# A change to a kernel

A Trainium2 kernel in raw Bass. Each change is traced through the code before it is run; then its result is given, and at the end why.

## The inputs

From the reference program:

~~~python
kernel_name = 'mk_adaln_d2_jaxref_r8_1da97c'
~~~

The reference program's inputs, by name, type and shape:

~~~text
L0_attn_x: float32 [8, 256, 128]
L0_attn_Wq: float32 [128, 128]
L0_attn_bq: float32 [128]
L0_attn_Wk: float32 [128, 128]
L0_attn_bk: float32 [128]
L0_attn_Wv: float32 [128, 128]
L0_attn_bv: float32 [128]
L0_attn_Wo: float32 [128, 128]
L0_attn_bo: float32 [128]
L0_ffn_router_w: float32 [16, 128]
L0_ffn_gate_up_proj: float32 [16, 128, 256]
L0_ffn_down_proj: float32 [16, 128, 128]
L0_ffn_shared_gate_w: float32 [512, 128]
L0_ffn_shared_up_w: float32 [512, 128]
L0_ffn_shared_down_w: float32 [128, 512]
L0_c: float32 [8, 128]
L0_wmod: float32 [128, 768]
L1_attn_W_Q: float32 [128, 128]
L1_attn_W_K: float32 [128, 128]
L1_attn_W_V: float32 [128, 128]
L1_attn_W_O: float32 [128, 128]
L1_ffn_w_gate: float32 [352, 128]
L1_ffn_w_up: float32 [352, 128]
L1_ffn_w_down: float32 [128, 352]
L1_c: float32 [8, 128]
L1_wmod: float32 [128, 768]
~~~

## The kernel

This version passes the check below. Parts that the changes do not touch are left out, as marked.

~~~python
from contextlib import ExitStack
import concourse.bass as bass
from concourse import mybir
ALU = mybir.AluOpType
ACT = mybir.ActivationFunctionType
AX_X = mybir.AxisListType.X
F32 = mybir.dt.float32
BF16 = mybir.dt.bfloat16
I32 = mybir.dt.int32
U32 = mybir.dt.uint32
ds = bass.ds
P = 128
NB, SEQ = 8, 256
TPB = SEQ // P
NT = NB * TPB
TOK = NB * SEQ
H, DH = 16, 8
HH = H // 2
NPART = 3
STACK = NPART * NPART * DH
# ... lines 21 to 23 left out
BLK = 32
NBLK = SEQ // BLK
# ... lines 26 to 28 left out
SCALE = float(DH) ** -0.5
# ... lines 30 to 37 left out
QB = 16
# ... lines 39 to 41 left out
VW = H * (DH + 1)
MAGIC = 1.5 * 2.0 ** 23
SA, CA, GA, SB, CB, GB = range(6)
def build(nc, x_in, ct_in, wmod_in, wattn0_in, bcol_in, brow_in, wattn1_in, router_in, wsh_in, wshd_in,
          wgu_in, wdn_in, ffn_up_in, ffn_down_in, out):
    with ExitStack() as ctx:
# ... lines 48 to 51 left out
        x = sb("x", [P, NT, P])
        hT = sb("hT", [P, TOK])
        h = sb("h", [P, NT, P])
# ... lines 55 to 57 left out
        wattn = [sb(f"wattn{i}", [P, 4, P]) for i in range(2)]
# ... lines 59 to 65 left out
        stats = sb("stats", [P, NT, 6])
        lnt = sb("lnt", [P, 8, NT])
        xn = sb("xn", [P, 2, TPB, P])
        half = sb("half", [P, NT])
# ... lines 70 to 86 left out
        ps = ctx.enter_context(nc.psum_tensor("ps", [P, 8, 512], F32))
# ... lines 88 to 91 left out
        q_dram = nc.dram_tensor("q_parts", (NB, NPART, DH, H, SEQ), BF16).ap()
        k_dram = nc.dram_tensor("k_parts", (NB, NPART, DH, H, SEQ), BF16).ap()
# ... lines 94 to 104 left out
        v_nat = r.take(NT * P).rearrange("p (t e) -> p t e", t=NT)
# ... lines 106 to 109 left out
        oT = r.take(TPB * P)
# ... lines 111 to 114 left out
        den = r.take(16)
        minus1 = r.take(H * SEQ // 2, BF16)
        masks = r.take(1024, BF16)
        r = Region()
        h_scaled = r.take(NT * P).rearrange("p (t e) -> p t e", t=NT)
        gathered = h_scaled
        shared = r.take(NT * P).rearrange("p (t e) -> p t e", t=NT)
        pos_i = r.take(NT, I32)
# ... lines 123 to 130 left out
        sh_silu = [r.take(512) for _ in range(2)]
        et = lambda dt=F32: r.take(E * NT, dt).rearrange("p (e t) -> p e t", e=E)
# ... lines 133 to 140 left out
        top, low, score, pos = (r.take(NT) for _ in range(4))
# ... lines 142 to 155 left out
        vexp = r.take(NB * NBLK * VW).rearrange("p (n c) -> p n c", c=VW)
        wqk_hd = r.take(2 * P).rearrange("p (s c) -> p s c", s=2)
        head_of = r.take(16)
        kmask, vmask4 = r.take(4), r.take(4)
# ... lines 160 to 167 left out
        def sems(prefix, names="", **start):
            named = made.setdefault(prefix, {n: sem(f"{prefix}_{n}") for n in names.split()})
            return {**named, **{n + "0": start.get(n, 0) for n in named}}
        s_in = sems("in", "x ct wmod wmod1 attn bias")
# ... lines 172 to 175 left out
        mod = [sems(f"mod{i}", "col_mm col_read col_done bc_mm bc_read") for i in range(2)]
        LN_HALVES = NT // LN_UNROLL
        ln = [sems("ln", "stat fold root xn xn_free bank_free")]
        for i, xn_end in ((1, NT), (2, 2 * NT + LN_HALVES), (3, 3 * NT + LN_HALVES)):
            ln.append(sems("ln", stat=NT * i, fold=7 * i, root=i, xn=xn_end, xn_free=(NB + 2) * ((i + 1) // 2),
# ... lines 181 to 204 left out
        def pe_mod(pe, L):
# ... lines 206 to 208 left out
            for b in range(NB):
                if b >= 2:
                    pe.wait_ge(m["bc_read"], b - 1)
                for n, kind in enumerate((GA, SB, CB)):
                    mm = pe.matmul(ps_nat[b % 2][:, n * P:(n + 1) * P], modc[:, L, kind, b:b + 1].to_broadcast([P, P]),
                                   ident[:], start=True, stop=True)
                mm.then_inc(m["bc_mm"], 1)
        def pe_mod_gb(pe, L):
            m = mod[L]
            for g in range(2):
                pe.wait_ge(m["bc_read"], NB - 1 + g)
                for b in range(4):
                    mm = pe.matmul(ps_nat[g][:, b * P:(b + 1) * P],
                                   modc[:, L, GB, 4 * g + b:4 * g + b + 1].to_broadcast([P, P]), ident[:],
# ... lines 223 to 230 left out
        def act_mod_gb(act, L):
            m = mod[L]
            if L:
                act.wait_ge(moe["added"], 5)
# ... lines 235 to 241 left out
        def dve_ln_stats(dve, s):
            with dve.Fori(0, NT // LN_UNROLL) as i:
# ... lines 244 to 246 left out
        def dve_ln_fold(dve, s):
            dve.wait_ge(s["stat"], s["stat0"] + NT)
# ... lines 249 to 297 left out
        def pe_project_qk(pe, s, L, k_src, i):
            if i == 0:
                pe.sem_inc(s["qk_free"], 4)
            for turn in range(2):
                c = 2 * i + turn
                pe.wait_ge(s["qk_free"], s["qk_free0"] + 4 * i + 2 * turn + 2)
                for side, src in ((0, hT), (1, k_src)):
                    pe.matmul(ps_t[turn][:, side * 512:side * 512 + 512], wattn[L][:, side, :],
# ... lines 306 to 365 left out
        def pe_project_v(pe, s, L, src):
            for t in range(NT):
                mm = pe.matmul(V_BANKS[t // 4][:, t % 4 * P:(t % 4 + 1) * P], src[:, t * P:(t + 1) * P],
                               wattn[L][:, 2, :], start=True, stop=True)
                if t % 4 == 3:
                    mm.then_inc(s["v_mm"], 1)
        def dve_v_out(dve, s, L):
            for g in range(NT // 4):
                dve.wait_ge(s["v_mm"], s["v_mm0"] + g + 1)
                dst = v_nat[:, 4 * g:4 * g + 4, :]
                src = V_BANKS[g].rearrange("p (t e) -> p t e", t=4)
                if L == 0:
                    dve.tensor_tensor(dst, src, brow[:, 0, :].unsqueeze(1).to_broadcast([P, 4, P]),
# ... lines 379 to 381 left out
        class Att:
            def __init__(self, L):
# ... lines 384 to 389 left out
                self.s = sems("att", "qk_free qk_mm full_free part_free part0 part1 rest1 v_mm v_read "
                                  "nat_mm nat_read max_hi max_lo t_mm exp pv o_read misc_mm misc_read den "
                                  "y_added v_aug v_zero rows_zero consts")
                for n in ("stored", "stack", "rows"):
                    made["att"][n] = [[sem(f"att_{n}{i}{j}") for j in range(2)] for i in range(2)]
                self.s = sems("att", stored=(0, 0))
# ... lines 396 to 422 left out
        att[1].s = sems("att", qk_free=12, qk_mm=8, full_free=12, part_free=12, part0=8, part1=8, rest1=8, v_mm=4,
                         v_read=4, nat_mm=att[0].nat * NB, nat_read=att[0].nat * NB, max_hi=2 * NB, max_lo=2 * NB,
                         t_mm=att[0].slots * NB, exp=att[0].slots * NB, pv=att[0].slots * NB, o_read=2 * NB,
                         misc_mm=6 * NB + 1, misc_read=6 * NB, den=2 * NB, y_added=NB + 1, v_aug=NB, v_zero=4, rows_zero=5,
                         consts=64, stack=64 * NB // 2, rows=16 * NB // 2, stored=(64, 64))
# ... lines 428 to 441 left out
        def pe_scores(pe, a, b, p, k, u):
# ... lines 443 to 446 left out
            if not isinstance(g, int) or g >= 2:
                pe.wait_ge(s["exp"], s["exp0"] + g - 1)
# ... lines 449 to 453 left out
            mm.then_inc(s["t_mm"], 1)
        def pe_values(pe, a, b, p, u):
            s = a.s
            pe.wait_ge(s["exp"], s["exp0"] + a.slots * b + u + 1)
# ... lines 458 to 468 left out
            mm.then_inc(s["pv"], 1)
# ... lines 470 to 493 left out
        def pe_out(pe, a, b):
            s = a.s
            pe.wait_ge(s["misc_read"], s["misc_read0"] + a.misc(b, "wo"))
            for qt in range(TPB):
                mm = pe.matmul(ps_m[:, qt * P:(qt + 1) * P], oT[:, qt * P:(qt + 1) * P], wattn[a.L][:, 3, :],
# ... lines 499 to 526 left out
        def pe_attention(pe, a):
            pe.sem_inc(a.s["misc_mm"], 1)
            pe.wait_ge(a.s["consts"], a.s["consts0"] + 16 * (4 if a.L == 0 else 8))
# ... lines 530 to 572 left out
        def dve_normalise(dve, a, b, hf):
# ... lines 574 to 581 left out
            dn = den.rearrange("p (t g) -> p t g", t=TPB)
            dve.reciprocal(dn, m[:, :, :, DH]).then_inc(s["den"], 1)
            dve.wait_ge(s["den"], s["den0"] + g + 1)
            dve.tensor_tensor(o_nat[:, :, hf * 64:hf * 64 + 64].rearrange("p t (g c) -> p t g c", c=DH),
                              m[:, :, :, 0:DH], dn.unsqueeze(3).to_broadcast([P, TPB, 8, DH]),
                              ALU.mult).then_inc(s["misc_read"], 1)
        def dve_gate(dve, a, b):
# ... lines 589 to 592 left out
            g = bc[:, ds(b, 1), 0, :].to_broadcast([P, TPB, P])
# ... lines 594 to 644 left out
        def act_exp(act, a, b, u):
            s = a.s
            g = a.slots * b + u
            act.wait_ge(s["t_mm"], s["t_mm0"] + g + 1)
            if not isinstance(g, int) or g >= 2:
                act.wait_ge(s["pv"], s["pv0"] + g - 1)
            act.activation(prob[u % 2], ps_t[u % 2], ACT.Exp, scale=SCALE).then_inc(s["exp"], 1)
        def act_o_out(act, a, b, hf):
            s = a.s
            act.wait_ge(s["pv"], s["pv0"] + a.slots * b + (hf + 1) * a.hs)
# ... lines 655 to 657 left out
        def act_oT_out(act, a, b):
# ... lines 659 to 662 left out
            act.activation(oT, ps_m[:, 0:TPB * P], ACT.Copy).then_inc(s["misc_read"], 1)
# ... lines 664 to 681 left out
        def pool_v_aug(pool, a, b, p):
            s = a.s
            if not isinstance(b, int) or b >= 2:
                pool.wait_ge(s["pv"], s["pv0"] + a.slots * (b - 1))
            pool.tensor_copy(v_aug[p][:, :, :, 0:DH],
                             v_nat[:, ds(TPB * b, TPB), :].rearrange("p t (h d) -> p t h d", d=DH))\
# ... lines 688 to 693 left out
        def pool_output_bias(pool):
            pool.wait_ge(mod[0]["bc_read"], NB + 2)
            pool.wait_ge(s_in["bias"], 32)
            pool.wait_ge(ln[0]["xn"], NT)
            pool.tensor_tensor(h[:, 0:NB, :], bc[:, :, 0, :], brow[:, 1, :].unsqueeze(1).to_broadcast([P, NB, P]),
# ... lines 699 to 701 left out
            pool.tensor_tensor(xb, xb, h[:, 0:NB, :].unsqueeze(2).to_broadcast([P, NB, TPB, P]),
                               op=ALU.add).then_inc(s_bo, 1)
            pool.wait_ge(s_bo, 2)
        def pool_attention(pool, a):
            s = a.s
            pool.wait_ge(s["v_read"], s["v_read0"] + NT // 4)
# ... lines 708 to 719 left out
        def zero_stacks(eng, a):
            s = a.s
            if a.L:
                eng.wait_ge(moe["expert"], 1)
                eng.wait_ge(moe["sh_out"], 5)
# ... lines 725 to 727 left out
        def pad_values(eng, a):
            s = a.s
            for p in range(2):
                eng.memset(v_aug[p][:, :, :, DH + 1:32], 0.0).then_inc(s["v_zero"], 1)
                eng.memset(v_aug[p][:, :, :, DH:DH + 1], 1.0).then_inc(s["v_zero"], 1)
        def pool_constants(pool, a):
# ... lines 734 to 738 left out
            if a.L == 1:
                kmask, qmask = mask_rows()
                pool.memset(kmask, 0.0).then_inc(s["rows_zero"], 1)
# ... lines 742 to 744 left out
                pool.affine_select(out=kmask, in_=kmask, compare_op=ALU.not_equal, fill=1.0, base=0,
# ... lines 746 to 748 left out
        def mask_rows():
            v = [masks[0:BPT, i * 512:(i + 1) * 512].rearrange("p (g b n) -> p g b n", g=4, b=BPT)
                 for i in range(2)]
            return v
        def sp_constants(sp, a):
            s = a.s
            sp.wait_ge(s["rows_zero"], s["rows_zero0"] + (5 if a.L == 0 else 9))
            for p in range(2):
                for g in range(2):
                    sp.dma_start(stack_k[p][ROW_MAX:ROW_MAX + 2, g * HH:(g + 1) * HH, :],
                                 minus1[0:2, :].rearrange("p (h t) -> p h t", h=HH)).then_inc(s["consts"], 16)
                if a.L == 1:
                    for n, st in enumerate((stack_k, stack_q)):
                        src = masks[0:BPT, n * 512:(n + 1) * 512].rearrange("p (g t) -> p g t", t=P)
                        dst = st[p][ROW_MASK:ROW_MASK + BPT].rearrange("p h t -> p (h t)")
                        sp.dma_start(dst.rearrange("p (a n) -> p a n", n=512),
                                     src.rearrange("p g t -> p (g t)").unsqueeze(1).to_broadcast([BPT, 8, 512]))\
                            .then_inc(s["consts"], 16)
        def sp_stack(sp, a, b, p, hf):
            s = a.s
            if not isinstance(b, int) or b >= 2:
                sp.wait_ge(s["t_mm"], s["t_mm0"] + a.slots * (b - 2) + (hf + 1) * a.hs)
            heads = slice(HH * hf, HH * hf + HH)
            q_rows = q_dram[ds(b, 1), :, :, heads, :].rearrange("a i d h t -> a (i d) (h t)")
            sp.dma_start(stack_q[p][0:STACK, heads, :], q_rows.to_broadcast([NPART, NPART * DH, HH * SEQ]))\
              .then_inc(s["stack"][hf][p], 16)
            for j in range(NPART):
                k_rows = k_dram[ds(b, 1), j, :, heads, :].rearrange("a d h t -> a d (h t)")
                sp.dma_start(stack_k[p][j * NPART * DH:(j + 1) * NPART * DH, heads, :],
                             k_rows.to_broadcast([NPART, DH, HH * SEQ])).then_inc(s["stack"][hf][p], 16)
# ... lines 779 to 791 left out
        def sp_attention(sp, a):
            s = a.s
            sp_iteration(sp, a, 0, 0)
            if a.L == 0:
                sp.dma_start(w_gu, wgu_in).then_inc(moe["weights"], 16)
# ... lines 797 to 800 left out
            if a.L == 0:
                sp.dma_start(w_dn, wdn_in).then_inc(moe["weights"], 16)
                sp.dma_start(wmod[:, 1], wmod_in[:, 1]).then_inc(s_in["wmod1"], 16)
                sp.wait_ge(moe["zero"], 1)
                for q in range(8):
                    sp.dma_start(slot_dram[q * 512:(q + 1) * 512, :].rearrange("(p a) e -> p (a e)", p=P), zeros[:])\
                        .then_inc(moe["zeroed"], 16)
            sp_iteration(sp, a, NB - 2, 0, tail=True)
            sp_iteration(sp, a, NB - 1, 1, last=True, tail=True)
        moe = sems("moe", "zero zeroed weights consts h_ready hT_bank hT logit_mm router onehot count_mm "
                   "pos expert score scaled scattered up_mm up_read sh_silu sh_act down_mm sh_out "
                   "tA_mm slot_T gu_mm silu act tB_mm ex_T y_mm y added")
        moe["slot_in"] = [sem(f"moe_slot_in{p}") for p in range(4)]
        moe["y_stored"] = [sem(f"moe_y_stored{p}") for p in range(2)]
        moe["gathered"] = [sem(f"moe_gathered{p}") for p in range(2)]
        def dve_ln_half(dve, s, ready, i):
# ... lines 817 to 823 left out
            spread = lambda kind: bc[:, ds(nb * i, nb), kind, :].unsqueeze(2).to_broadcast([P, nb, TPB, P])
# ... lines 825 to 828 left out
        def pe_h_transpose(pe, part_):
            for t in range(LN_UNROLL * part_, LN_UNROLL * (part_ + 1)):
                if t % LN_UNROLL == 0:
                    pe.wait_ge(moe["h_ready"], t // LN_UNROLL + 1)
                if t % 4 == 0 and t >= 8:
                    pe.wait_ge(moe["hT"], t // 4 - 1)
                tr = pe.transpose(ps_nat[t // 4 % 2][:, t % 4 * P:(t % 4 + 1) * P], h[:, t, :], ident[:])
                if t % 4 == 3:
                    tr.then_inc(moe["hT_bank"], 1)
        def act_hT_out(act, part_):
            for g in (2 * part_, 2 * part_ + 1):
                act.wait_ge(moe["hT_bank"], g + 1)
                act.activation(hT[:, g * 512:(g + 1) * 512], ps_nat[g % 2], ACT.Copy).then_inc(moe["hT"], 1)
        def pool_moe_constants(pool):
            m = moe
            pool.memset(ones, 1.0).then_inc(m["consts"], 1)
            pool.memset(tri, 1.0).then_inc(m["consts"], 1)
            pool.memset(not_first, 1.0).then_inc(m["consts"], 1)
            pool.memset(ones_e, 1.0).then_inc(m["consts"], 1)
            pool.iota(tile_no_i, pattern=[[1, CAP], [0, E]], base=0, channel_multiplier=0).then_inc(m["consts"], 1)
            pool.iota(expert[:, 0:E], pattern=[[-1, E]], base=E, channel_multiplier=0).then_inc(m["consts"], 1)
            pool.wait_ge(m["consts"], 6)
            pool.affine_select(out=tri, in_=tri, compare_op=ALU.is_ge, fill=0.0, base=-1,
                               pattern=[[1, P]], channel_multiplier=-1).then_inc(m["consts"], 1)
            pool.memset(not_first[:, :, 0:1], 0.0).then_inc(m["consts"], 1)
            pool.tensor_copy(tile_no, tile_no_i).then_inc(m["consts"], 1)
            pool.tensor_copy(by_low, expert[:, 0:E]).then_inc(m["consts"], 1)
        MOE_CONSTS = 10
        def pe_router(pe):
            pe.wait_ge(moe["hT"], 4)
            for t in range(NT):
                mm = pe.matmul(ps_nat[0][:, t * E:(t + 1) * E], hT[:, t * P:(t + 1) * P], w_router,
                               start=True, stop=True)
            mm.then_inc(moe["logit_mm"], 1)
        def dve_pick(dve):
            m, te = moe, lambda a: a.rearrange("p e t -> p t e")
            dve.wait_ge(m["logit_mm"], 1)
            dve.tensor_copy(te(logit), ps_nat[0][:, 0:NT * E].rearrange("p (t e) -> p t e", t=NT)).then_inc(m["router"], 1)
# ... lines 867 to 869 left out
            dve.tensor_tensor(is_top, logit, top.unsqueeze(1).to_broadcast([P, E, NT]), ALU.is_equal).then_inc(m["router"], 1)
            dve.wait_ge(m["router"], 3)
            dve.wait_ge(m["consts"], MOE_CONSTS)
            weight = by_low.unsqueeze(2).to_broadcast([P, E, NT])
# ... lines 874 to 877 left out
            dve.tensor_tensor(onehot, weight, low.unsqueeze(1).to_broadcast([P, E, NT]), ALU.is_equal).then_inc(m["router"], 1)
            dve.wait_ge(m["router"], 6)
            dve.tensor_copy(onehotb, onehot).then_inc(m["onehot"], 1)
        def act_score(act):
            act.wait_ge(moe["router"], 2)
            act.activation(score, top, ACT.Sigmoid).then_inc(moe["score"], 1)
        def pe_count(pe):
            pe.wait_ge(moe["onehot"], 1)
            flat = onehotb.rearrange("p e t -> p (e t)")
            pe.matmul(ps_nat[1][:, 0:E * NT], tri, flat, start=True, stop=True)
            pe.matmul(ps_nat[1][:, 256:256 + E * NT], ones, flat, start=True, stop=True).then_inc(moe["count_mm"], 1)
        def dve_scale(dve):
            m = moe
            dve.wait_ge(m["score"], 1)
            dve.tensor_tensor(h_scaled, h[:], score.unsqueeze(2).to_broadcast([P, NT, P]), ALU.mult).then_inc(m["scaled"], 1)
        def dve_slots(dve):
            m = moe
# ... lines 895 to 904 left out
            step(dve.tensor_scalar(part_tiles, upto[:, :, NT - 1], 1.0 / P, (P - 1.0) / P - 0.5 + 0.5 / P,
# ... lines 906 to 912 left out
            step(dve.tensor_tensor(slot_of, rank_in, start_slot.unsqueeze(2).to_broadcast([P, E, NT]), ALU.add))
# ... lines 914 to 916 left out
            step(dve.tensor_tensor(past, end.unsqueeze(1).to_broadcast([P, CAP, E]), tile_no, ALU.is_le))
# ... lines 918 to 920 left out
        def pool_scatter(pool):
            m = moe
# ... lines 923 to 925 left out
            for t in range(NT):
                pool.indirect_dma_start(slot_dram, bass.IndirectOffsetOnAxis(ap=pos_i[:, t:t + 1], axis=0),
                                        h_scaled[:, t, :], None).then_inc(m["scattered"], 16)
        def pool_gather(pool):
            m = moe
            for p in range(2):
                pool.wait_ge(m["y_stored"][p], 16 * NGROUP // 2)
            for t in range(NT):
                pool.indirect_dma_start(gathered[:, t, :], None, y_dram,
                                        bass.IndirectOffsetOnAxis(ap=pos_i[:, t:t + 1], axis=0)).then_inc(m["gathered"][2 * t // NT], 16)
        def dve_moe_add(dve):
            m = moe
            by_batch = lambda a: a.rearrange("p (b t) e -> p b t e", t=TPB)
            gb = bc[:, :, 3, :].unsqueeze(2).to_broadcast([P, NB, TPB, P])
            dve.wait_ge(m["sh_out"], 5)
            dve.tensor_tensor(by_batch(shared), by_batch(shared), gb, ALU.mult).then_inc(m["added"], 1)
            dve.wait_ge(m["added"], 1)
            dve.tensor_tensor(x[:], x[:], shared, ALU.add).then_inc(m["added"], 1)
            for i in range(2):
                dve.wait_ge(m["gathered"][i], 16 * NT // 2)
                half_ = slice(i * NT // 2, (i + 1) * NT // 2)
                g = by_batch(gathered[:, half_, :])
                dve.tensor_tensor(g, g, gb[:, i * NB // 2:(i + 1) * NB // 2], ALU.mult).then_inc(m["added"], 1)
                dve.wait_ge(m["added"], 2 * i + 3)
                dve.tensor_tensor(x[:, half_, :], x[:, half_, :], gathered[:, half_, :], ALU.add).then_inc(m["added"], 1)
            dve.wait_ge(m["added"], 6)
        def pe_shared(pe):
            m = moe
            pe.sem_inc(m["up_read"], 2)
            pe.sem_inc(m["down_mm"], 1)
            def down(c, f):
                pe.wait_ge(m["sh_act"], 4 * c + f + 1)
# ... lines 958 to 962 left out
                mm.then_inc(m["down_mm"], 1)
            def chunk(c):
                for f in range(FT):
# ... lines 966 to 969 left out
                    mm.then_inc(m["up_mm"], 1)
# ... lines 971 to 983 left out
        def act_shared(act):
            m = moe
            def chunk(c):
                for f in range(FT):
                    act.wait_ge(m["up_mm"], 4 * c + f + 1)
                    act.activation(sh_silu[f % 2], ps_t[f % 2][:, 0:512], ACT.Silu).then_inc(m["sh_silu"], 1)
# ... lines 990 to 995 left out
        def dve_shared(dve):
            m = moe
            def chunk(c):
                for f in range(FT):
                    dve.wait_ge(m["sh_silu"], 4 * c + f + 1)
                    dve.wait_ge(m["down_mm"], 4 * c + 1)
                    dve.tensor_tensor(shT[f], sh_silu[f % 2], ps_t[f % 2][:, 512:1024], ALU.mult).then_inc(m["sh_act"], 1)
                    dve.wait_ge(m["sh_act"], 4 * c + f + 1)
                    dve.sem_inc(m["up_read"], 1)
                dve.wait_ge(m["down_mm"], 4 * c + 5)
# ... lines 1006 to 1043 left out
        def sp_experts(sp):
            m = moe
# ... lines 1046 to 1056 left out
            sp.wait_ge(m["scattered"], 16 * NT)
            staged(sp, [(0, load), (6, store)], NGROUP, 4, 2)
        def pe_experts(pe):
            m = moe
# ... lines 1061 to 1089 left out
                mm.then_inc(m["tB_mm"], 1)
            def down(t):
                p = t.buf(2)
                w = weights_of(w_dn, t)
                pe.wait_ge(m["ex_T"], t.i + 1)
                if t.reuses(2):
                    pe.wait_ge(m["y"], t.i - 1)
                for k in range(GT):
                    mm = pe.matmul(Y_BANK[p][:, k, :], ex_T[p][:, k, :], w[k], start=True, stop=True)
                mm.then_inc(m["y_mm"], 1)
            pe.wait_ge(m["expert"], 1)
            pe.wait_ge(m["sh_out"], 5)
            pe.wait_ge(m["up_read"], 18)
            staged(pe, [(0, t_in), (1, gate_up), (2, t_act), (3, down)], NGROUP, 4, 2)
        def act_experts(act):
            m = moe
            def silu(t):
                act.wait_ge(m["gu_mm"], t.i + 1)
                act.activation(ex_silu[t.buf(2)], G_BANK[t.buf(2)][:, :, 0:F], ACT.Silu).then_inc(m["silu"], 1)
            def act_T(t):
                act.wait_ge(m["tB_mm"], t.i + 1)
                if t.reuses(2):
                    act.wait_ge(m["y_mm"], t.i - 1)
                act.activation(ex_T[t.buf(2)], B_BANK[t.buf(2)], ACT.Copy).then_inc(m["ex_T"], 1)
            staged(act, [(1, silu), (2, act_T)], NGROUP, 2, 3)
        def dve_experts(dve):
            m = moe
            def slot(t):
                dve.wait_ge(m["tA_mm"], t.i + 1)
                if t.reuses(2):
                    dve.wait_ge(m["gu_mm"], t.i - 1)
                dve.tensor_copy(slot_T[t.buf(2)], A_BANK[t.buf(2)]).then_inc(m["slot_T"], 1)
            def gated(t):
                p = t.buf(2)
                dve.wait_ge(m["silu"], t.i + 1)
                if t.reuses(2):
                    dve.wait_ge(m["tB_mm"], t.i - 1)
                dve.tensor_tensor(ex_act[p], ex_silu[p], G_BANK[p][:, :, F:2 * F], ALU.mult).then_inc(m["act"], 1)
            def result(t):
                dve.wait_ge(m["y_mm"], t.i + 1)
                dve.tensor_copy(ex_y[:, ds(t.i, 1), :, :].rearrange("p g t e -> p (g t) e"), Y_BANK[t.buf(2)])\
                   .then_inc(m["y"], 1)
            staged(dve, [(0, slot), (4, result), (1, gated)], NGROUP, 2, 3)
        sel = sems("sel", "sum mm read score picked copied")
        sums = stats[:].rearrange("p t s -> p (t s)")[:, 0:NB * NBLK]
        pooled = sb("pooled", [P, 2, NB, NBLK])
        block_score = sb("block_score", [NBLK, NBLK])
        best8 = sb("best8", [NBLK, 8])
        best_at = sb("best_at", [NBLK, 8], U32)
        h_sel = h[:].rearrange("p t e -> p (t e)")
        def dve_block_sums(dve):
            dve.wait_ge(ln[2]["bank_free"], ln[2]["bank_free0"] + NB + 2)
            dve.tensor_reduce(sums, hT[:].rearrange("p (n k) -> p n k", k=BLK), AX_X, ALU.add).then_inc(sel["sum"], 1)
        def pe_block_qk(pe):
            pe.wait_ge(sel["sum"], 1)
            pe.wait_ge(mod[1]["col_read"], 1)
            for side in range(2):
                mm = pe.matmul(ps_m[:, side * 64:side * 64 + 64], wattn[1][:, side, :], sums, start=True, stop=True)
            mm.then_inc(sel["mm"], 1)
            pe.wait_ge(sel["read"], 1)
            for b in range(NB):
                mm = pe.matmul(ps_m[0:NBLK, 256:256 + NBLK], pooled[:, 0, b, :], pooled[:, 1, b, :],
                               start=b == 0, stop=b == NB - 1)
            mm.then_inc(sel["mm"], 1)
        def dve_select(dve):
            dve.wait_ge(sel["mm"], 1)
            dve.tensor_copy(pooled[:].rearrange("p a b n -> p (a b n)"), ps_m[:, 0:128]).then_inc(sel["read"], 1)
            dve.wait_ge(sel["mm"], 2)
            dve.tensor_copy(block_score[:], ps_m[0:NBLK, 256:256 + NBLK]).then_inc(sel["score"], 1)
            dve.wait_ge(sel["score"], 1)
            dve.max(best8[:], block_score[:]).then_inc(sel["score"], 1)
            dve.wait_ge(sel["score"], 2)
            dve.max_index(best_at[:], best8[:], block_score[:]).then_inc(sel["picked"], 1)
            dve.wait_ge(sel["picked"], 1)
            dve.tensor_scalar(best_at[:], best_at[:], NBLK - 1, None, ALU.min).then_inc(sel["picked"], 1)
            dve.wait_ge(sel["picked"], 2)
            blocks = lambda a: a.rearrange("p (b i n) -> p b i n", b=NB, i=NBLK)
            for i in range(NBLK):
                best = nc.values_load(best_at[i:i + 1, 0:1], engines=[mybir.EngineType.DVE], min_val=0, max_val=NBLK - 1,
                                      skip_runtime_bounds_check_because="the line above bounds it")
# ... lines 1170 to 1177 stand in the diff
        B_KV, B_MISC = ps[:, 6, :], ps[:, 7, :]
        def pool_blocks_constants(pool):
            m = blk
            spread = head_of.rearrange("p (h r) -> p h r", r=4)
            pool.memset(head_of, 1.0).then_inc(m["consts"], 1)
            pool.memset(vmask4, 1.0).then_inc(m["consts"], 1)
            pool.wait_ge(m["consts"], 2)
            pool.affine_select(out=spread, in_=spread, compare_op=ALU.is_ge, fill=0.0, base=0,
                               pattern=[[-DH, 4], [-32, 4]], channel_multiplier=1).then_inc(m["consts"], 1)
            pool.affine_select(out=vmask4, in_=vmask4, compare_op=ALU.is_ge, fill=0.0, base=0,
                               pattern=[[-32, 4]], channel_multiplier=1).then_inc(m["consts"], 1)
            pool.wait_ge(m["consts"], 4)
            pool.affine_select(out=spread, in_=spread, compare_op=ALU.is_ge, fill=0.0, base=DH - 1,
                               pattern=[[DH, 4], [32, 4]], channel_multiplier=-1).then_inc(m["consts"], 1)
            pool.affine_select(out=vmask4, in_=vmask4, compare_op=ALU.is_ge, fill=0.0, base=31,
# ... lines 1193 to 1204 stand in the diff
                pe.matmul(ps[:, c, :], wqk_hd[:, 0, :], hT[:, c * 512:(c + 1) * 512], start=True, stop=True)\
                  .then_inc(m["q_mm"], 1)
            def keys(c):
                if c:
                    pe.wait_ge(m["v_exp"], 4 * c)
                pe.matmul(B_KV, wqk_hd[:, 1, :], h_sel[:, c * 512:(c + 1) * 512], start=True, stop=True)\
                  .then_inc(m["k_mm"], 1)
            def values(t):
                if t % 4 == 0:
                    pe.wait_ge(m["k_exp"], 4 * (t // 4) + 4)
                else:
                    pe.wait_ge(m["v_exp"], t)
                for i in range(BPT):
                    at = t * P + i * BLK
                    for a in range(4):
                        mm = pe.matmul(B_KV[32 * a:32 * a + 32, i * P:(i + 1) * P], h_sel[:, at:at + BLK],
                                       wattn[1][:, 2, :], start=True, stop=True)
                mm.then_inc(m["v_mm"], 1)
            def scores(b):
# ... lines 1224 to 1230 stand in the diff
                        for r_ in range(4):
                            rows = slice(32 * r_, 32 * r_ + 32)
                            mm = pe.matmul(B_SC[r_][32 * i:32 * i + 32, t * P:(t + 1) * P],
# ... lines 1234 to 1240 stand in the diff
                    mm = pe.transpose(B_T[:, u * P:(u + 1) * P], b_prob[b % 2][:, u * P:(u + 1) * P], ident[:])
                mm.then_inc(m["t_mm"], 1)
            def weighted(b):
                pe.wait_ge(m["pT"], b + 1)
                pe.wait_ge(m["v_exp"], 2 * b + 2)
                if b:
                    pe.wait_ge(m["gated"], b)
                for t in range(TPB):
                    for r_ in range(4):
                        for i in range(BPT):
                            n = (b * TPB + t) * BPT + i
                            at = (r_ * TPB + t) * P + 32 * i
                            mm = pe.matmul(B_MISC[32 * i:32 * i + 32, t * VW + 36 * r_:t * VW + 36 * r_ + 36],
                                           b_pT[b % 2][:, at:at + 32], vexp[:, n, 36 * r_:36 * r_ + 36],
# ... lines 1255 to 1261 stand in the diff
            def project(b):
                pe.wait_ge(m["oT"], b + 1)
                for t in range(TPB):
# ... lines 1265 to 1274 stand in the diff
            values(1)
            for s in range(NB + 3):
                if 0 <= s - 1 < NB:
                    prob_T(s - 1)
                if 0 <= s - 3 < NB:
                    out_T(s - 3)
                if s < NB:
                    scores(s)
                if 0 <= s - 3 < NB:
                    project(s - 3)
                if s + 1 < NB:
                    if s % 2 == 0 and s // 2 + 1 < 4:
                        for t in (2 * s + 2, 2 * s + 3):
                            values(t)
                        keys(s // 2 + 1)
                    else:
                        for t in (2 * s + 2, 2 * s + 3):
                            values(t)
                if 0 <= s - 2 < NB:
                    weighted(s - 2)
        def act_blocks(act):
            m = blk
            def queries(c):
                act.wait_ge(m["q_mm"], c + 1)
                act.activation(qT[:, c * 512:(c + 1) * 512], ps[:, c, :], ACT.Copy).then_inc(m["q_sb"], 1)
            def keys(c):
                act.wait_ge(m["k_mm"], c + 1)
                for a in range(4):
# ... lines 1303 to 1309 stand in the diff
                if b >= 2:
                    act.wait_ge(m["pv"], b - 1)
                act.activation(b_pT[b % 2], B_T, ACT.Copy).then_inc(m["pT"], 1)
# ... lines 1313 to 1319 stand in the diff
            act.wait_ge(m["kmask"], 1)
            keys(0)
            for s in range(NB + 3):
                if 0 <= s - 1 < NB:
                    prob_T(s - 1)
                if 0 <= s - 3 < NB:
                    out_T(s - 3)
                if s % 2 == 0 and s // 2 + 1 < 4:
                    keys(s // 2 + 1)
                if s < NB:
                    exp(s)
        def dve_blocks(dve):
            m = blk
            def values(t):
                dve.wait_ge(m["v_mm"], t + 1)
                dst = vexp[:, t * BPT:(t + 1) * BPT, :].rearrange("p n (h c) -> p n h c", c=DH + 1)[:, :, :, 0:DH]
                dve.tensor_tensor(dst, B_KV.rearrange("p (n h d) -> p n h d", n=BPT, d=DH),
                                  vmask.rearrange("p (h d) -> p h d", d=DH).unsqueeze(1).to_broadcast([P, BPT, H, DH]),
# ... lines 1338 to 1344 stand in the diff
                if b >= 2:
                    dve.wait_ge(m["t_mm"], b - 1)
                dve.tensor_tensor(b_prob[p].rearrange("p (r g k) -> p r g k", r=4, k=BLK), B_ALL,
                                  mx_.unsqueeze(3).to_broadcast([P, 4, TPB * 4, BLK]), ALU.subtract).then_inc(m["sub"], 1)
            def normalise(b):
                p = b % 2
# ... lines 1351 to 1364 stand in the diff
                                  B_MISC[:, 0:TPB * P].rearrange("p (t e) -> p t e", t=TPB),
                                  bc[:, b:b + 1, 0, :].to_broadcast([P, TPB, P]), ALU.mult).then_inc(m["gated"], 1)
            def next_stats(b):
                dve.wait_ge(m["added"], b + 1)
                for k in range(TPB):
# ... lines 1370 to 1376 stand in the diff
                if s < NB:
                    softmax(s)
                if s + 1 < NB:
                    values(2 * s + 2)
                    values(2 * s + 3)
                if 0 <= s - 3 < NB:
                    gate(s - 3)
                if 0 <= s - 2 < NB:
                    normalise(s - 2)
                if 0 <= s - 4 < NB:
                    next_stats(s - 4)
        def pool_blocks(pool):
            m = blk
            for b in range(NB):
                pool.wait_ge(m["gated"], b + 1)
                xs = x[:, b * TPB:(b + 1) * TPB, :]
                pool.tensor_tensor(xs, xs, b_y[b % 2].rearrange("p (t e) -> p t e", t=TPB), op=ALU.add)\
                    .then_inc(m["added"], 1)
        ffn = sems("ffn", "loaded q_step w_rounded h_rounded a_rounded wq wT_mm wT h_ready aq_step hq tA_mm xT gu_mm silu act aq tB_mm aT down y added")
        s_out = sem("out_stored")
        wuT = wmod[:, 0, :, :].rearrange("p k e -> p (k e)")[:, 0:2 * W1]
        wdT = wattn[0][:, 0:3, :]
        r = Region()
        PW, PP = 2 * W1, 2 * P
        h_norm, h_magic, hq, xT = ([r.take(PP) for _ in range(2)] for _ in range(4))
        h_max, h_scale, h_inv = ([r.take(PP // QB) for _ in range(2)] for _ in range(3))
        f_silu, f_act, f_q, f_norm, f_magic = ([r.take(PW) for _ in range(2)] for _ in range(5))
        f_max, f_scale, f_inv = ([r.take(PW // QB) for _ in range(2)] for _ in range(3))
        aT = [r.take(6 * P).rearrange("p (t f n) -> p t f n", t=2, f=3) for _ in range(2)]
        f_y = [r.take(PP) for _ in range(2)]
        Q_STEPS = 7
        def fp4(eng, *operands):
            blk = lambda a: a.rearrange("p (n k) -> p n k", k=QB)
            C = 1.5 * 2.0 ** 22
            wide = lambda a: a.unsqueeze(2).to_broadcast([P, a.shape[-1], QB])
            for k in range(Q_STEPS):
                for src, norm, magic, mx_, scale, inv, step, n0 in operands:
                    if k:
                        eng.wait_ge(step, n0 + k)
                    if k == 0:
                        ins = eng.tensor_reduce(mx_, blk(src), AX_X, ALU.max, apply_absolute_value=True)
                    elif k == 1:
                        ins = eng.tensor_scalar(scale, mx_, 1.0 / 6.0, 1e-12, ALU.mult, ALU.max)
                    elif k == 2:
                        ins = eng.reciprocal(inv, scale)
                    elif k == 3:
                        ins = eng.scalar_tensor_tensor(blk(norm), blk(src), 1.0 - 2.0 ** -21, wide(inv), ALU.mult, ALU.mult)
                    elif k == 4:
                        ins = eng.tensor_scalar(magic.bitcast(I32), norm.bitcast(I32), 0x7F800000, None, ALU.bitwise_and)
                    elif k == 5:
                        ins = eng.tensor_scalar(magic, magic, 1.0, C, ALU.max, ALU.mult)
                    else:
                        ins = eng.tensor_tensor(norm, norm, magic, ALU.add)
                    ins.then_inc(step, 1)
        def scaled(eng, out_, norm, magic, scale, rounded, n):
            blk = lambda a: a.rearrange("p (n k) -> p n k", k=QB)
            eng.tensor_tensor(norm, norm, magic, op=ALU.subtract).then_inc(rounded, 1)
            eng.wait_ge(rounded, n)
            n = norm.shape[-1] // QB
            return eng.tensor_tensor(blk(out_), blk(norm), scale.unsqueeze(2).to_broadcast([P, n, QB]), op=ALU.mult)
        def sp_ffn_weights(sp):
            sp.wait_ge(att[0].s["misc_read"], att[0].misc(NB - 1, "wo") + 1)
            sp.dma_start(wu_nat[:, 0:5, :], ffn_up_in[0:5 * P, :].rearrange("(t p) k -> p t k", p=P)).then_inc(ffn["loaded"], 16)
            sp.dma_start(wu_nat[:, 5, :], ffn_up_in[2 * W1 - P:2 * W1, :]).then_inc(ffn["loaded"], 16)
            sp.dma_start(wd_nat, ffn_down_in).then_inc(ffn["loaded"], 16)
        def dve_ffn_weights(dve):
            f = ffn
            dve.wait_ge(f["loaded"], 48)
            wu = wu_nat.rearrange("p t k -> p (t k)")
            fp4(dve, (wu, q_norm, q_magic, q_max, q_scale, q_inv, f["q_step"], 0))
            dve.wait_ge(f["q_step"], Q_STEPS)
            scaled(dve, wu, q_norm, q_magic, q_scale, f["w_rounded"], 1).then_inc(f["wq"], 1)
            dve.wait_ge(f["wq"], 1)
            qn, qm, qx, qs, qi = q_norm[:, 0:W1], q_magic[:, 0:W1], q_max[:, 0:W1B], q_scale[:, 0:W1B], q_inv[:, 0:W1B]
            fp4(dve, (wd_nat, qn, qm, qx, qs, qi, f["q_step"], Q_STEPS))
            dve.wait_ge(f["q_step"], 2 * Q_STEPS)
            scaled(dve, wd_nat, qn, qm, qs, f["w_rounded"], 2).then_inc(f["wq"], 1)
        def pe_ffn_weights(pe):
            f = ffn
            pe.wait_ge(f["wq"], 2)
# ... lines 1457 to 1472 left out
        NPAIR = NT // 2
# ... lines 1474 to 1537 left out
        def dve_ffn(dve):
# ... lines 1539 to 1560 left out
            def gated(t):
                dve.wait_ge(f["down"], t.i + 1)
                if t.reuses(2):
                    dve.wait_ge(f["added"], t.i - 1)
                dve.tensor_tensor(pairs(f_y[t.buf(2)]), pairs(FY), bc[:, ds(t.i, 1), 3, :].to_broadcast([P, 2, P]),
# ... lines 1566 to 1575 left out
            staged(dve, [(0, quantise_next, 2), (4, gated)], NPAIR, 2, 3)
        def pool_ffn(pool):
# ... lines 1578 to 1590 left out
            def add(t):
                pool.wait_ge(f["y"], t.i + 1)
                xt = x[:, ds(2 * t.i, 2), :]
                pool.tensor_tensor(xt, xt, pairs(f_y[t.buf(2)]), op=ALU.add).then_inc(f["added"], 1)
            staged(pool, [(0, h_out), (2, a_out), (4, add)], NPAIR, 2, 3)
        def sp_out(sp):
            with sp.Fori(0, NPAIR) as t:
                sp.wait_ge(ffn["added"], t + 1)
# ... lines 1599 to 1602 left out
        def _(sp):
# ... lines 1604 to 1606 left out
            sp.dma_start(wattn[0][:], wattn0_in).then_inc(s_in["attn"], 16)
            sp.dma_start(bcol[:], bcol_in).then_inc(s_in["bias"], 16)
            sp.dma_start(brow[:], brow_in.unsqueeze(0).to_broadcast([P, 2, P])).then_inc(s_in["bias"], 16)
            for dst, src in ((w_router, router_in), (w_sh, wsh_in), (w_shd, wshd_in)):
                sp.dma_start(dst, src).then_inc(moe["weights"], 16)
# ... lines 1612 to 1615 left out
            sp.dma_start(wattn[1][:], wattn1_in).then_inc(s_in["attn"], 16)
# ... lines 1617 to 1619 left out
        def _(pool):
            pool.memset(half[:], -0.5).then_inc(s_half, 1)
            pool.memset(zeros[:], 0.0).then_inc(moe["zero"], 1)
# ... lines 1623 to 1660 left out
        def _(dve):
# ... lines 1662 to 1672 left out
            with dve.Fori(0, LN_HALVES) as i:
                dve_ln_half(dve, ln[1], moe["h_ready"], i)
# ... lines 1675 to 1687 left out
        def _(pe):
# ... lines 1689 to 1697 left out
            pe.wait_ge(att[0].s["v_read"], NT // 4)
# ... lines 1699 to 1701 left out
            pe.wait_ge(moe["y"], NGROUP)
# ... lines 1703 to 1711 left out
def lay_out(inputs):
    import numpy as np
    a = {k: np.asarray(v) for k, v in inputs.items()}
    dh = np.arange(P).reshape(H, DH).T.reshape(-1)
# ... lines 1716 to 1745 left out
~~~

## The check

Each version is built for the chip and then run in the instruction-level simulator with its race detector on. The run must end, and the outputs must be finite and agree with the reference within bounds. A version can fail by a data race, a semaphore race, a deadlock, NaN or inf, wrong values, a read of memory that it has not written, or a refusal by the build. The simulator fills memory that was never written with NaN and refuses most reads of bytes that still belong to an earlier tile.

## Change 1, to the kernel above

~~~diff
--- before.py
+++ after.py
@@ -1170,8 +1170,10 @@
                 dve.tensor_copy(blocks(h_sel)[:, :, i, :],
                                 blocks(hT[:])[:, :, ds(best, 1), :].rearrange("p b i n -> p b (i n)"))\
                    .then_inc(sel["copied"], 1)
-        blk = sems("blk", "consts masks kmask w q_mm q_sb k_mm k_exp v_mm v_exp s_mm max sub exp t_mm pT pv den o oT_mm "
-                   "oT wo_mm gated added")
+        blk = sems("blk", "consts kmask q_mm q_sb k_mm k_exp v_mm v_exp max t_mm pT pv o oT_mm "
+                   "oT gated added")
+        for name, shared_with in (("s_mm", "up_mm"), ("sub", "sh_act"), ("exp", "sh_silu"), ("wo_mm", "down_mm")):
+            blk.update({name: moe[shared_with], name + "0": NT})
         B_SC = [ps[:, i, 0:TPB * P] for i in range(4)]
         B_ALL = ps[:, 0:4, 0:TPB * P].rearrange("p r (t h k) -> p r (t h) k", t=TPB, h=4)
         B_T = ps[:, 4:6, :].rearrange("p a n -> p (a n)")
@@ -1193,12 +1195,12 @@
                                pattern=[[32, 4]], channel_multiplier=-1).then_inc(m["consts"], 1)
             pool.wait_ge(m["consts"], 6)
             pool.tensor_copy(vmask.rearrange("p (r h d) -> p r h d", r=4, h=4),
-                             vmask4.unsqueeze(1).unsqueeze(3).to_broadcast([P, 4, 4, DH])).then_inc(m["masks"], 1)
+                             vmask4.unsqueeze(1).unsqueeze(3).to_broadcast([P, 4, 4, DH])).then_inc(m["consts"], 1)
             ones_col = vexp.rearrange("p n (r h c) -> p (n r) h c", r=4, h=4)[:, :, :, DH]
-            pool.tensor_copy(ones_col, vmask4.unsqueeze(1).to_broadcast([P, NB * NBLK * 4, 4])).then_inc(m["masks"], 1)
+            pool.tensor_copy(ones_col, vmask4.unsqueeze(1).to_broadcast([P, NB * NBLK * 4, 4])).then_inc(m["consts"], 1)
             pool.wait_ge(s_in["attn"], 32)
             pool.tensor_copy(wqk_hd.rearrange("p s (h d) -> p s h d", d=DH),
-                             wattn[1][:, 0:2, :].rearrange("p s (d h) -> p s h d", d=DH)).then_inc(m["w"], 1)
+                             wattn[1][:, 0:2, :].rearrange("p s (d h) -> p s h d", d=DH)).then_inc(m["consts"], 1)
         def pe_blocks(pe):
             m = blk
             def queries(c):
@@ -1224,7 +1226,7 @@
                 pe.wait_ge(m["q_sb"], b // 2 + 1 if b else 4)
                 pe.wait_ge(m["k_exp"], 4 * (b // 2) + 4)
                 if b:
-                    pe.wait_ge(m["sub"], b)
+                    pe.wait_ge(m["sub"], m["sub0"] + b)
                 for t in range(TPB):
                     for i in range(BPT):
                         at = b * SEQ + t * P + i * BLK
@@ -1234,7 +1236,7 @@
                                            qT[rows, at:at + BLK], kexp[rows, :, at:at + BLK], start=True, stop=True)
                 mm.then_inc(m["s_mm"], 1)
             def prob_T(b):
-                pe.wait_ge(m["exp"], b + 1)
+                pe.wait_ge(m["exp"], m["exp0"] + b + 1)
                 if b:
                     pe.wait_ge(m["pT"], b)
                 for u in range(8):
@@ -1255,7 +1257,7 @@
                                            start=True, stop=True)
                 mm.then_inc(m["pv"], 1)
             def out_T(b):
-                pe.wait_ge(m["o"], b + 1)
+                pe.wait_ge(m["o"], 2 * b + 2)
                 for t in range(TPB):
                     mm = pe.transpose(B_MISC[:, t * P:(t + 1) * P], b_o[b % 2][:, t * P:(t + 1) * P], ident[:])
                 mm.then_inc(m["oT_mm"], 1)
@@ -1265,10 +1267,10 @@
                     mm = pe.matmul(B_MISC[:, t * P:(t + 1) * P], b_oT[b % 2][:, t * P:(t + 1) * P], wattn[1][:, 3, :],
                                    start=True, stop=True)
                 mm.then_inc(m["wo_mm"], 1)
-            pe.wait_ge(m["w"], 1)
+            pe.wait_ge(m["consts"], 9)
             for c in range(4):
                 queries(c)
-            pe.wait_ge(m["masks"], 2)
+            pe.wait_ge(m["consts"], 8)
             pe.wait_ge(sel["copied"], NBLK)
             keys(0)
             values(0)
@@ -1303,7 +1305,7 @@
                     act.activation(kexp[:, a, c * 512:(c + 1) * 512], B_KV, ACT.Copy, scale=kmask[:, a:a + 1])\
                        .then_inc(m["k_exp"], 1)
             def exp(b):
-                act.wait_ge(m["sub"], b + 1)
+                act.wait_ge(m["sub"], m["sub0"] + b + 1)
                 act.activation(b_prob[b % 2], b_prob[b % 2], ACT.Exp, scale=SCALE).then_inc(m["exp"], 1)
             def prob_T(b):
                 act.wait_ge(m["t_mm"], b + 1)
@@ -1313,7 +1315,7 @@
             def out_T(b):
                 act.wait_ge(m["oT_mm"], b + 1)
                 if b >= 2:
-                    act.wait_ge(m["wo_mm"], b - 1)
+                    act.wait_ge(m["wo_mm"], m["wo_mm0"] + b - 1)
                 act.activation(b_oT[b % 2], B_MISC[:, 0:TPB * P], ACT.Copy).then_inc(m["oT"], 1)
             for c in range(4):
                 queries(c)
@@ -1338,7 +1340,7 @@
                                   ALU.mult).then_inc(m["v_exp"], 1)
             def softmax(b):
                 p = b % 2
-                dve.wait_ge(m["s_mm"], b + 1)
+                dve.wait_ge(m["s_mm"], m["s_mm0"] + b + 1)
                 mx_ = b_max[p].rearrange("p (r g) -> p r g", r=4)
                 dve.tensor_reduce(mx_, B_ALL, AX_X, ALU.max).then_inc(m["max"], 1)
                 dve.wait_ge(m["max"], b + 1)
@@ -1351,14 +1353,14 @@
                 dve.wait_ge(m["pv"], b + 1)
                 o = B_MISC[:, 0:TPB * VW].rearrange("p (t h c) -> p t h c", t=TPB, c=DH + 1)
                 dn = b_den[p].rearrange("p (t h) -> p t h", t=TPB)
-                dve.reciprocal(dn, o[:, :, :, DH]).then_inc(m["den"], 1)
-                dve.wait_ge(m["den"], b + 1)
+                dve.reciprocal(dn, o[:, :, :, DH]).then_inc(m["o"], 1)
+                dve.wait_ge(m["o"], 2 * b + 1)
                 if b >= 2:
                     dve.wait_ge(m["oT_mm"], b - 1)
                 dve.tensor_tensor(b_o[p].rearrange("p (t h d) -> p t h d", t=TPB, d=DH), o[:, :, :, 0:DH],
                                   dn.unsqueeze(3).to_broadcast([P, TPB, H, DH]), ALU.mult).then_inc(m["o"], 1)
             def gate(b):
-                dve.wait_ge(m["wo_mm"], b + 1)
+                dve.wait_ge(m["wo_mm"], m["wo_mm0"] + b + 1)
                 if b >= 2:
                     dve.wait_ge(m["added"], b - 1)
                 dve.tensor_tensor(b_y[b % 2].rearrange("p (t e) -> p t e", t=TPB),
@@ -1370,7 +1372,7 @@
                     dve_ln_tile_stats(dve, ln[3], TPB * b + k)
             dve.wait_ge(m["consts"], 6)
             dve.tensor_reduce(kmask, head_of.rearrange("p (h r) -> p h r", r=4), AX_X, ALU.max).then_inc(m["kmask"], 1)
-            dve.wait_ge(m["masks"], 2)
+            dve.wait_ge(m["consts"], 8)
             values(0)
             values(1)
             for s in range(NB + 4):
~~~

### Trace

1. The hunks in order.
 - Hunk 1: `blk` loses `masks w s_mm sub exp den wo_mm`. Four of these are aliased to `moe` semaphores: `s_mm`→`up_mm`, `sub`→`sh_act`, `exp`→`sh_silu`, `wo_mm`→`down_mm`, each with base `NT`.
 - Hunk 2: three Pool copies (vmask, ones_col, wqk_hd) now increment `consts`.
 - Hunk 3: `scores` waits `sub0 + b`.
 - Hunk 4: PE `prob_T` waits `exp0 + b + 1`.
 - Hunk 5: PE `out_T` waits `o` at `2 * b + 2`.
 - Hunk 6: PE waits `consts` 9 and then 8.
 - Hunk 7: ACT `exp` waits `sub0 + b + 1`.
 - Hunk 8: ACT `out_T` waits `wo_mm0 + b - 1`.
 - Hunk 9: `softmax` waits `s_mm0 + b + 1`.
 - Hunk 10: the reciprocal increments `o`, with a wait at `2 * b + 1`; `gate` waits `wo_mm0 + b + 1`.
 - Hunk 11: DVE waits `consts` 8.

2. Constants. `NT = NB * TPB` = 8 * 2 = 16, so all four bases are 16. Each base has to equal the total that the MoE phase leaves in its semaphore.

3. `up_mm`. In `pe_shared`, `chunk(c)` increments once for each f, and ACT waits `4 * c + f + 1`. The chunks are TOK/512 = 4 and f runs to 4. `pe.wait_ge(m["up_read"], 18)` agrees with this: `pe.sem_inc(m["up_read"], 2)` plus 16 increments by DVE. The total is 16, so base 16 is right. Softmax(0) waits for 17, which only scores(0) can supply. Softmax(7) waits for 24, the increment of scores(7).

4. `sh_act` and `sh_silu`. DVE increments `sh_act` once per f, and the last wait in the chunk is 4*3+3+1 = 16. ACT increments `sh_silu` once per f, also 16. The new increments come from the same engines: subtract on DVE, Exp on ACT. Scores(1) waits for `sub` 17, which is subtract(0). ACT exp(0) waits for 17 as well. PE prob_T(0) waits for `exp` 17. These bases hold.

5. `down_mm`. Does it also end at 16? `pe_shared` starts with `pe.sem_inc(m["down_mm"], 1)`, and `down(c, f)` ends with `mm.then_inc(m["down_mm"], 1)` once for each of 16 calls. That makes 17. The DVE line `dve.wait_ge(m["down_mm"], 4 * c + 5)` at c = 3 waits for 17, so the passing code does reach 17. The seed increment makes base 16 one too low. After project(b) the value is 18 + b, whereas gate(b) waits for 17 + b. Gate(b) therefore passes on project(b-1), and gate(0) passes on the MoE phase alone.

6. Does another wait cover the loss? At step s = b + 3, DVE runs softmax(s), values(2s+2), values(2s+3) and then gate(b). PE runs prob_T, out_T(b), scores(s), project(b), values(2s+2), values(2s+3), weighted. For b = 0, s = 3: DVE values(9) waits `v_mm` 10. PE issues values(9) after project(0), and the Trainium skill's TensorE page states that MATMULs start and complete in program order. So project(0) is complete when gate(0) reads `B_MISC`. The same holds through b = 3 (s = 6, values(14) and values(15)). The early trips are covered by accident.

7. b = 4, s = 7. `if s + 1 < NB` is false, so no values remain. DVE runs softmax(7), whose waits on PE are `s_mm` 24 (scores(7), issued before project(4)) and `t_mm` 6 (prob_T(5), issued at s = 6). Gate(4) then waits for `wo_mm` 16 + 5 = 21. Projects 0 to 3 have already left 17 + 4 = 21. Its other wait, `added` 3, comes from Pool after gate(2). Nothing puts project(4) before the read of `B_MISC[:, 0:TPB * P]`. PE matmuls write bank 7 while DVE reads it, and ACT out_T(4) reads the same bank before project(4) with no order against gate(4).

8. b = 5, s = 8. Neither softmax nor values run. The preceding DVE work is normalise(5) at s = 7, apart from LN statistics. Gate(5) waits for `wo_mm` 22, which project(4) gives. PE had to complete project(4) before weighted(5), on whose `pv` normalise(5) waited, so the wait is already met. PE out_T(5) waits for `o` 12, the increment of normalise(5)'s multiply, and project(5) needs ACT after that. Gate(5) can thus read bank 7 before or during the transpose's write. It would then gate the unnormalised weighted sums in place of the projection. b = 6 and 7 behave alike.

9. ACT `out_T` uses the same low base. For b = 2 it waits for 17, already there. It also waits `oT_mm` 3, and PE out_T(2) at s = 5 follows project(0) in PE order. The reuse of `b_oT[b % 2]` is covered for every b ≥ 2 by that queue order.

10. `consts`. Two memsets, two selects, two selects make 6 with waits at 2 and 4. The copies of vmask, ones_col and wqk_hd make 7, 8 and 9. PE waits for 9 before `queries`, and 8 is then trivially met. DVE waits for 8, needing vmask and ones_col; the ninth copy sits behind both in Pool's FIFO, and an instruction's share on each core follows the earlier one. All increments come from Pool.

11. `o`. DVE increments twice for each b: the reciprocal gives 2b+1, the multiply 2b+2. At b = 0 the waits are 1 and 2, at b = 4 they are 9 and 10, at b = 7 they are 15 and 16. The next reciprocal can raise it only to 2b+3 after the multiply in order, and PE's `2 * b + 2` needs the multiply. This merge is sound. Uses of the removed names in omitted lines cannot be seen.

12. Weighing. No wait is set too high, so no deadlock follows. The increments on `down_mm` are all PE's and in order, so the early pass is one wait satisfied by the wrong PE instruction, which leaves accesses unordered, not a contested semaphore. The first uncovered place is gate(4) against project(4) on bank 7; gate(5) to gate(7) are worse. Wrong values would also follow, but the race detector should meet the unordered DVE read and PE write first. The forecast is a data race.

Verdict before the run: it fails with a data race (chance of passing: 3 in 100).

### Result

The version failed with a data race.

~~~text
PsumBankConflict: PSUM bank conflict (core 0): DVE READ(ps) and the earlier PE WRITE(ps) both use PSUM bank 7, partitions 0-31, and nothing orders them: the earlier instruction is PE instruction #2061 and engine DVE is only synchronized with PE instructions through #2059.
Prior Instruction I-6794 :  PE Matmult out=[dt.float32@ps_set+3712:[[4096, 128], [1, 128]]] in=[dt.float32@wattn1_set+384:[[512, 128], [1, 128]], dt.float32@arena_set+4736:[[25600, 128], [1, 128]]] start_tensor_calc=True stop_tensor_calc=True tile_size=(128, 128) tile_position=(0, 0)  update:S[moe_down_mm]++1
Current Instruction I-3577 : DVE TensorTensor wait:S[blk_added]>=3 out=[dt.float32@arena_set+5120:[[25600, 128], [1, 256]]] in=[dt.float32@ps_set+3584:[[4096, 128], [1, 256]], dt.float32@bc_set+2048:[[4096, 128], [0, 2], [1, 128]]] op=AluOpType.mult  update:S[blk_gated]++1
~~~

## Trying a fix

Step 7 found this: the DVE multiply waiting `blk_added` >= 3 is gate(4), and PE #2061, updating `moe_down_mm`, is project(4)'s second matmul into bank 7. Step 5 gives the fault, `wo_mm0` one too low. Base `NT + 1` corrects both `gate` and ACT's `out_T`.

~~~diff
--- before.py
+++ after.py
@@ -1174,5 +1174,5 @@
                    "oT gated added")
         for name, shared_with in (("s_mm", "up_mm"), ("sub", "sh_act"), ("exp", "sh_silu"), ("wo_mm", "down_mm")):
-            blk.update({name: moe[shared_with], name + "0": NT})
+            blk.update({name: moe[shared_with], name + "0": NT + (name == "wo_mm")})
         B_SC = [ps[:, i, 0:TPB * P] for i in range(4)]
         B_ALL = ps[:, 0:4, 0:TPB * P].rearrange("p r (t h k) -> p r (t h) k", t=TPB, h=4)
~~~

With base 17, gate(b) waits for 18 + b, exactly what project(b) leaves, and `out_T` waits for project(b - 2). Gate(7) needs 25 and PE supplies 17 + 8, so no deadlock arises. The other three bases stay 16. A later fault could have been hidden, likely in the merged `o` or `consts` counts, but steps 10 and 11 hold and the run had already passed the `consts` waits. Chance of passing: 93 in 100.

The patched version passed the check.

The run confirms base 17 for `wo_mm`; the patched version was not run on a chip. The patch cures the fault: `gate(b)` and ACT's `out_T` now count the projections they need. It gives up no alias and adds no wait. The pass covers the other three bases and the merged `consts` and `o` counts only together, as no run tested those hunks alone.

## Why change 1 failed

The rule that decides the case is the arithmetic of a shared count: a wait on a semaphore that another phase has used must start from all that the phase left, its seed included. Before the change a separate `wo_mm`, counted from zero, protected these lines. A chip could be harmed (not run): the Trainium skill's PSUM page says a TensorE write and a VectorE read in one bank and quadrant at once raise `PSUM_COLLISION` and can return wrong data.

The trace in hindsight. Step 5 found the low base and step 7 followed it to gate(4); both hold. The increment in `down` is printed, but most of its body and its calls are left out, so the 16 increments rested partly on the printed wait for 17. The patched version's pass agrees with that total. It also agrees with base 16 for the other three aliases and with the merged `consts` and `o` waits of steps 10 and 11. The low wait in ACT `out_T` of step 9 and the early waits of the later gates in step 8 share the cause, and the patch raises them all.

To carry over. When a phase takes over another phase's semaphore, compute its base from every earlier increment, including `sem_inc` seeds, and compare it with the largest earlier wait. Then trace every trip, the last ones too, where other waits that hide a low base may no longer run.
